# A change to a kernel

A Trainium2 kernel in raw Bass. Each change is traced through the code before it is run; then its result is given, and at the end why.

## The kernel

This version passes the check below. Parts that the changes do not touch are left out, as marked.

~~~python
import math
from contextlib import ExitStack
import numpy as np
import concourse.bass as bass
from concourse import mybir
P = 128
ALU = mybir.AluOpType
ACT = mybir.ActivationFunctionType
F32 = mybir.dt.float32
FR = mybir.dt.float32r
BF16 = mybir.dt.bfloat16
I32 = mybir.dt.int32
# ... lines 13 to 16 left out
class Turn:
    def __init__(self, i, c, u=2):
        self.i, self.c, self.u = i, c, u
    def plus(self, d):
        return Turn(self.i, self.c + d, self.u)
    def times(self, m, d=0):
        return self.i * (self.u * m) + (self.c * m + d)
    @property
    def n(self):
        return self.times(1)
# ... lines 27 to 31 left out
    def par(self):
# ... lines 33 to 36 left out
    def n_from(self, first):
        return not isinstance(self.i, int) or self.n >= first
    def within(self, end):
        return not isinstance(self.i, int) or 0 <= self.n < end
def xattn_ffn_kernel(nc, x, ctx_in, pos, Wq, Wkv, Wout, bout, Wg, W1, W2, W3, out):
    B, N, D = x.shape
    CD = ctx_in.shape[2]
    E, H, _ = W1.shape
    TOKENS = B * N
    T = TOKENS // P
    KC = D // P
    HEADS, HD = 32, 8
    RG = 4
    GH = 4
    GW = GH * HD
    TR = 4
# ... lines 53 to 55 left out
    RC = TOKENS + P
    NBLK = 2 * TOKENS // P + E - 1
    SPARE = E - 1
    NPAIR = T + 6
    RW = D + 1
    NOWHERE = 1 << 20
    assert N == 64 and P == 2 * N and T % 8 == 0 and CD == P and D == 2 * P
# ... lines 63 to 65 left out
    pos_rows = pos.rearrange("b n c -> (b n) c").rearrange("(t p) c -> p t c", p=P)
    routed = nc.dram_tensor("routed_rows", (E * RC + SPARE * P, RW), F32, kind="Internal").ap()
    results = nc.dram_tensor("result_rows", (2 * TOKENS, D), F32, kind="Internal").ap()
    with ExitStack() as es:
        def sb(name, shape, dt=F32):
            return es.enter_context(nc.sbuf_tensor(name, shape, dt))
        def sem(name):
            return es.enter_context(nc.semaphore(name))
        ps_s = es.enter_context(nc.psum_tensor("logit_banks", [P, RG * 512], F32))
        ps_qkv = es.enter_context(nc.psum_tensor("qkv_banks", [P, 1024], F32))
        ps_nd = es.enter_context(nc.psum_tensor("bank6", [P, 512], F32))
        ps_tr = es.enter_context(nc.psum_tensor("bank7", [P, 512], F32))
# ... lines 78 to 84 stand in the diff
        x_sb = sb("x_sb", [P, 2, D])
        ctx_sb = sb("ctx_sb", [P, 2, CD])
        xn = sb("xn", [P, 2, D])
        stats = sb("stats", [P, 2, 6])
        mv = sb("mv", [P, NPAIR, 2, 2])
        var_eps = sb("var_eps", [P, NPAIR, 2])
        rstd = sb("rstd", [P, NPAIR, 2])
        negmean = sb("negmean", [P, NPAIR, 2])
        bias = sb("bias", [P, NPAIR, 2])
        std1 = sb("std1", [P, NPAIR])
# ... lines 95 to 105 stand in the diff
        top8 = sb("top8", [P, T, 8])
        idx8 = sb("idx8", [P, 8], U32)
        onehot = sb("onehot", [P, 2, E])
        chosen = sb("chosen", [P, E], BF16)
        seen = sb("seen", [P, E], BF16)
        place = sb("place", [P, E])
        place2 = sb("place2", [P, 2, E])
        slots = sb("slots", [P, TR, 2], I32)
        ident = sb("ident", [P, P])
        tri = sb("tri", [P, P], BF16)
        ones_bf = sb("ones_bf", [P, P], BF16)
        mask32 = sb("mask32", [P, 32])
        mask = sb("mask", [P, GH])
# ... lines 119 to 126 stand in the diff
        iota_ei = sb("iota_ei", [P, E], I32)
        region = sb("region", [P, E])
# ... lines 129 to 136 stand in the diff
        wout_sb = sb("wout_sb", [P, KC, D + E])
        wg_raw = sb("wg_raw", [E, D])
        wg_sum = sb("wg_sum", [E, 1])
        wg_mean = sb("wg_mean", [E, 1])
        wg_c = sb("wg_c", [E, D])
        w12a = sb("w12a", [P, E, D])
        w12b = sb("w12b", [H - P, E, D])
        w12_hi = sb("w12_hi", [P, E, KC, 2 * H], FR)
        w3_raw = sb("w3_raw", [P, KC, E, HP + H2])
        w3_hi = sb("w3_hi", [P, E, 2, D], FR)
        cntf = sb("cntf", [1, E])
        nblk = sb("nblk", [1, E])
# ... lines 149 to 157 left out
        blk_first = sb("blk_first", [1, NBLK])
        blk_row = sb("blk_row", [1, NBLK])
        cnt_i = sb("cnt_i", [1, E], I32)
        row_i = sb("row_i", [1, NBLK], I32)
        RB = 8
        xb = sb("xb", [P, RB, RW])
        act_h = sb("act_h", [P, 2, H])
        gated = sb("gated", [P, 2, HP + H2])
        kqT_third = sb("kqT_third", [P, 512])
        blk_dest = sb("blk_dest", [P, RB], I32)
        wdiff = sb("wdiff", [P, T])
# ... lines 169 to 174 stand in the diff
            late = early("late", [P, 6144])
            mid = early("mid", [P, 4096])
            xT = early("xT", [P, TR, 3 * P])
        pT = late[:, 0:2048]
        vst = late[:, 2048:4096].rearrange("p (t v c) -> p t v c", t=2, c=32)
        qm = late[:, 4096:6144].rearrange("p (t c b h k) -> p t c b h k", t=2, c=KC, b=2, h=GH)
        km = mid[:, 0:1024].rearrange("p (c b h k) -> p c b h k", c=KC, b=2, h=GH)
# ... lines 182 to 188 stand in the diff
        x_hi = sb("x_hi", [P, 2, D], FR)
        x_lo = sb("x_lo", [P, 2, D], FR)
        h_hi = sb("h_hi", [P, 2, 2, P], FR)
        h_lo = sb("h_lo", [P, 2, 2, P], FR)
        wqk_in = sem("wqk_in")
        wqk_ready = sem("wqk_ready")
        pos_in = sem("pos_in")
        w_in = sem("w_in")
        wf1_in = sem("wf1_in")
        wf2_in = sem("wf2_in")
        wf3_in = sem("wf3_in")
        in_tile = [sem("in_even"), sem("in_odd")]
        pool_const = sem("pool_const")
        pool_step = sem("pool_step")
        dve_const = sem("dve_const")
        dve_step = sem("dve_step")
        rope_tables = sem("rope_tables")
        wt_done = sem("wt_done")
        waits_over = sem("waits_over")
        wt_hi = sem("wt_hi")
        wt_sb = sem("wt_sb")
        stats1_done, mv1_done, xn_done, xb_done = (sem(s) for s in ("stats1_done", "mv1_done", "xn_done", "xb_done"))
        eps_done, rstd_done, negmean_done, bias_done, std_done = (
            sem(s) for s in ("eps_done", "rstd_done", "negmean_done", "bias_done", "std_done"))
        xT_done, xT_sb, qk_done, v_done, v_sb = (sem(s) for s in ("xT_done", "xT_sb", "qk_done", "v_done", "v_sb"))
        rope_done, rot_done = sem("rope_done"), sem("rot_done")
# ... lines 215 to 220 stand in the diff
        rden_done, norm_done, out_done, x1_done = (sem(s) for s in ("rden_done", "norm_done", "out_done", "x1_done"))
        stats2_done, mv2_done = sem("stats2_done"), sem("mv2_done")
        x2c_done = sem("x2c_done")
        top_done, rank_done, rank_read, slot_done = (
            sem(s) for s in ("top_done", "rank_done", "rank_read", "slot_done"))
        route_step = sem("route_step")
        chosen_done = sem("chosen_done")
        scattered = [sem(f"scattered{n}") for n in range(TR)]
        spare_in = sem("spare_in")
        cnt_done, cnt_i_done, tab_step, row_done, pad_in, pad2_in = (
            sem(s) for s in ("cnt_done", "cnt_i_done", "tab_step", "row_done", "pad_in", "pad2_in"))
        blk_in = [sem(f"blk_in{n}") for n in range(RB)]
        bT_hi, hT_hi = sem("bT_hi"), sem("hT_hi")
        bT_done, bT_sb, h_done, silu_done, gated_done, hT_done, hT_sb, y_done, y_copied = (
            sem(s) for s in ("bT_done", "bT_sb", "h_done", "silu_done", "gated_done", "hT_done", "hT_sb",
                             "y_done", "y_copied"))
        y_out = [sem(f"y_out{n}") for n in range(RB)]
        dest_done = sem("dest_done")
        wdiff_done, wexp_done, wtop_done = sem("wdiff_done"), sem("wexp_done"), sem("wtop_done")
        wg_done, wg_sb = sem("wg_done"), sem("wg_sb")
# ... lines 241 to 247 stand in the diff
        NWB = NWT - 10
        wt_banks = [banks[0], banks[1], banks[2], banks[3]]
        ps_h, ps_y, ps_hT = banks[0:2], banks[2:4], banks[4:6]
        woutT, boutT = late[:, 0:512], late[:, 512:768]
        y_sb = w12a[:, 0:RB, :]
        y_in = mid[:].rearrange("p (v k a d) -> p v k a d", v=4, k=2, a=2)
        o_sb = late[:, 0:2048].rearrange("p (v a d) -> p v a d", v=4, a=2)
        y_half = rope_a[:].rearrange("p (a d) -> p a d", a=2)
        def weight_bank(n):
            if n < E * KC:
                return 1, n // KC, n % KC
# ... lines 259 to 262 left out
        def weight_copy(n):
# ... lines 264 to 269 left out
            first = 0 if kind == 1 else H
            hi = w12_hi[:, e, c, first:first + H]
            return hi, ps[:, 0:H], [(w12_lo[:, e, c, first:first + H], ps[:, 0:H], hi)]
# ... lines 273 to 276 left out
        def banks_of(t, slot):
            if not isinstance(t.i, int) or t.c < T:
                return range(0)
            k = (t.c - T) * 4 + slot
            return range(sum(SLOT_BANKS[:k]), sum(SLOT_BANKS[:k + 1]))
        block = es.enter_context(nc.Block())
        def apart(eng):
            eng.sem_inc(waits_over, 1)
        def wait_past(eng, semaphore, value):
            if not (isinstance(value, int) and value <= 0):
                eng.wait_ge(semaphore, value)
        def pipeline(body):
            def do(stage, t, *args):
                if t.within(T):
                    stage(t, *args)
            for c in range(-6, T + 4):
                body(do, Turn(0, c, TR))
        def blocks(eng, body, after, prepare=None):
            def do(stage, b):
                if b.within(NBLK):
                    stage(b)
# ... lines 298 to 301 left out
        def pad_experts(eng, first, padded):
            eng.wait_ge(cnt_i_done, 1)
            counts = [eng.alloc_register(f"count{first + n}") for n in range(E // 2)]
            eng.load(counts, cnt_i[0:1, first:first + E // 2])
            for n, reg in enumerate(counts):
                rows = eng.snap(reg, min_val=0, max_val=TOKENS)
                eng.dma_start(routed[bass.ds(rows + (first + n) * RC, P), :], pad_row[:]).then_inc(padded, 16)
# ... lines 309 to 316 left out
        def upto(value):
            return min(value, T) if isinstance(value, int) else value
        def upto2(value):
            return min(value, 2 * T) if isinstance(value, int) else value
        @block.sync
        def _(sp):
            def load_tile(t):
                wait_past(sp, xb_done, t.n - 1)
                wait_past(sp, xT_done, t.n - 1)
                sp.dma_start(x_sb[:, t.par, :], x_rows[bass.ds(t.times(P), P), :]).then_inc(in_tile[t.par], 16)
                sp.dma_start(ctx_sb[:, t.par, :], ctx_rows[bass.ds(t.times(P), P), :]).then_inc(in_tile[t.par], 16)
            load_tile(Turn(0, 0, TR))
            sp.dma_start(wg_raw[:], Wg).then_inc(wg_in, 16)
            sp.dma_start(wq_raw[:], Wq.rearrange("(c p) n -> p c n", p=P)).then_inc(wqk_in, 16)
            sp.dma_start(wkv_raw[:], Wkv).then_inc(wqk_in, 16)
            sp.dma_start(pos_sb[:], pos_rows).then_inc(pos_in, 16)
            load_tile(Turn(0, 1, TR))
# ... lines 334 to 339 left out
                    sp.dma_start(w12b[:], W1[:, P:H, :].rearrange("e h d -> h e d")).then_inc(wf1_in, 16)
                if c in (6, 8):
                    k = (c - 6) // 2
                    sp.dma_start(w3_raw[:, k, :, 0:H], W3[:, k * P:(k + 1) * P, :].rearrange("e p h -> p e h"))\
                        .then_inc(wf3_in, 16)
                    sp.dma_start(w3_raw[:, k, :, HP:HP + H - P],
                                 W3[:, k * P:(k + 1) * P, P:H].rearrange("e p h -> p e h")).then_inc(wf3_in, 16)
                if 10 <= c < 10 + SPARE:
                    r0 = E * RC + (c - 10) * P
                    sp.dma_start(routed[r0:r0 + P, :], pad_row[:]).then_inc(spare_in, 16)
            def send_max(t):
# ... lines 351 to 358 stand in the diff
                    do(load_tile, t.plus(6))
                if t.c == 2:
                    sp.wait_ge(pool_const, N_POOL_CONST)
                load_ffn(t.c)
            pipeline(body)
            sp.wait_ge(wt_done, E * KC)
            sp.dma_start(w12a[:], W2[:, 0:P, :].rearrange("e h d -> h e d")).then_inc(wf2_in, 16)
            sp.dma_start(w12b[:], W2[:, P:H, :].rearrange("e h d -> h e d")).then_inc(wf2_in, 16)
            pad_experts(sp, 0, pad_in)
            sp.wait_ge(row_done, 1)
            sp.wait_ge(pad_in, 16 * (E // 2))
            sp.wait_ge(pad2_in, 16 * (E // 2))
            sp.wait_ge(spare_in, 16 * SPARE)
            for par in range(TR):
                sp.wait_ge(scattered[par], 32 * (T // TR))
            def load_block(b):
# ... lines 375 to 378 left out
                row = sp.value_load(row_i[0:1, bass.ds(b.n, 1)], min_val=0, max_val=E * RC + (SPARE - 1) * P)
                sp.dma_start(xb[:, b.slot(RB), :], routed[bass.ds(row, P), :]).then_inc(blk_in[b.slot(RB)], 16)
# ... lines 381 to 391 left out
            with sp.Fori(1, T // 8) as i:
# ... lines 393 to 397 left out
        def _(pool):
            nc.gpsimd.memset(minus_half[:], -0.5).then_inc(pool_const, 1)
            nc.gpsimd.memset(ident[:], 0.0).then_inc(pool_step, 1)
            nc.gpsimd.memset(mask32[:], 1.0).then_inc(pool_step, 1)
            nc.gpsimd.memset(tri[:], 1.0).then_inc(pool_step, 1)
            nc.gpsimd.memset(pad_row[:], 0.0).then_inc(pool_step, 1)
            pool.wait_ge(pool_step, 4)
            nc.gpsimd.affine_select(out=ident[:], in_=ident[:], compare_op=ALU.not_equal, fill=1.0, base=0,
                                    pattern=[[-1, P]], channel_multiplier=1).then_inc(pool_const, 1)
            nc.gpsimd.affine_select(out=mask32[:], in_=mask32[:], compare_op=ALU.is_ge, fill=0.0, base=0,
                                    pattern=[[-4, 32]], channel_multiplier=1).then_inc(pool_step, 1)
            pool.wait_ge(pool_step, 5)
            nc.gpsimd.affine_select(out=mask32[:], in_=mask32[:], compare_op=ALU.is_ge, fill=0.0, base=3,
                                    pattern=[[4, 32]], channel_multiplier=-1).then_inc(pool_const, 1)
            nc.gpsimd.affine_select(out=tri[:], in_=tri[:], compare_op=ALU.is_gt, fill=0.0, base=0,
                                    pattern=[[1, P]], channel_multiplier=-1).then_inc(pool_const, 1)
# ... lines 414 to 419 stand in the diff
                j = t.c + 4
                kinds = slice(0 if t.plus(4).within(T) else 1, 2 if t.plus(-2).within(T) else 1)
                if kinds.start == 0:
                    pool.wait_ge(mv1_done, t.n + 5)
                if kinds.stop == 2:
                    pool.wait_ge(mv2_done, t.n - 1)
                nc.gpsimd.tensor_scalar(var_eps[:, j, kinds], mv[:, j, kinds, 1], EPS, None, ALU.add)\
                    .then_inc(eps_done, 1)
                nc.gpsimd.tensor_scalar(negmean[:, j, kinds], mv[:, j, kinds, 0], -1.0, None, ALU.mult)\
                    .then_inc(negmean_done, 1)
                pool.wait_ge(eps_done, j + 1)
                nc.gpsimd.tensor_tensor(rstd[:, j, kinds], var_eps[:, j, kinds], minus_half[:, kinds], ALU.pow)\
# ... lines 432 to 440 left out
            def normalise_x(t):
                pool.wait_ge(negmean_done, t.n + 1)
                wait_past(pool, xT_done, t.n - 1)
                nc.gpsimd.tensor_scalar(xn[:, t.par, :], x_sb[:, t.par, :], negmean[:, t.n, 0:1],
                                        rstd[:, t.n, 0:1], ALU.add, ALU.mult).then_inc(xn_done, 1)
            def add_bias(t):
                pool.wait_ge(w_in, 16 * N_W)
                nc.gpsimd.tensor_tensor(xres[:, bass.ds(t.n, 1), :].rearrange("p a d -> p (a d)"),
                                        x_sb[:, t.par, :], bout_sb[:], ALU.add).then_inc(xb_done, 1)
            def mask_keys(t):
                pool.wait_ge(kqT_sb, t.n + 1)
                wait_past(pool, s_done, t.n)
                for c in range(KC):
                    nc.gpsimd.tensor_tensor(
                        km[:, c], kqT(t)[:, KC + c].rearrange("p (b k) -> p b k", b=2).unsqueeze(2).broadcast_to(
                            [P, 2, GH, N]),
                        mask[:].unsqueeze(1).unsqueeze(3).broadcast_to([P, 2, GH, N]), ALU.mult).then_inc(km_done, 1)
            def scatter(t):
                pool.wait_ge(slot_done, t.n + 1)
                pool.wait_ge(x2c_done, t.n + 1)
                for k in range(2):
                    nc.gpsimd.indirect_dma_start(
                        routed[:, :], bass.IndirectOffsetOnAxis(ap=slots[:, t.slot(TR), k:k + 1], axis=0),
                        xs[:, t.slot(TR), k, :], None).then_inc(scattered[t.slot(TR)], 16)
# ... lines 465 to 468 left out
            pool.wait_ge(dve_const, N_DVE_CONST)
            def body(do, t):
                do(rotate, t.plus(2))
                if t.plus(4).within(T) or t.plus(-2).within(T):
# ... lines 473 to 478 left out
            def take_dest(b):
# ... lines 480 to 482 left out
                nc.gpsimd.tensor_copy(blk_dest[:, b.slot(RB):b.slot(RB) + 1], xb[:, b.slot(RB), D:RW])\
# ... lines 484 to 497 left out
        def _(dve):
            V = nc.vector
            def stats_of_x(t):
                dve.wait_ge(in_tile[t.par], t.half * 32 + 32)
                wait_past(dve, mv1_done, t.n)
                V.bn_stats(stats[:, 0, :], x_sb[:, t.par, :]).then_inc(stats1_done, 1)
# ... lines 504 to 506 left out
            def rope(t):
# ... lines 508 to 513 left out
                qk = ps_qkv[:].rearrange("p (x f) -> p x f", x=2)[:, :, 0:D]
# ... lines 515 to 517 left out
                for i in range(2):
                    sn = sin_t[:, t.n, i, :]
                    o = rope_b.rearrange("p (x s i h c) -> p x s i h c", x=2, s=2 * RG, i=2, c=4)[:, :, :, i]
                    q = qk.rearrange("p x (s i h c) -> p x s i h c", s=2 * RG, i=2, c=4)[:, :, :, 1 - i]
                    for x in range(2):
                        ins = V.tensor_tensor(
                            o[:, x], q[:, x],
                            sn.unsqueeze(1).unsqueeze(1).broadcast_to([P, 2 * RG, GH, 4]), ALU.mult)
                ins.then_inc(rope_done, 1)
            def keep_gate(t):
                dve.wait_ge(std_done, t.n + 1)
                dve.wait_ge(gate_w_sb, 2)
                V.scalar_tensor_tensor(gate_x[:, t.slot(TR + 1), :], ps_a, std1[:, t.n:t.n + 1], gate_b[:],
                                       ALU.mult, ALU.add).then_inc(gate_x_done, 1)
            def peak(t):
                dve.wait_ge(s_done, t.n + 1)
                for half in range(2):
# ... lines 535 to 540 stand in the diff
                V.reciprocal(rden[:], ps_nd[:, D:2 * D]).then_inc(rden_done, 1)
            def normalise_attn(t):
                dve.wait_ge(rden_done, t.n + 1)
                wait_past(dve, out_done, t.n)
                V.tensor_tensor(attnT[:], ps_nd[:, 0:D], rden[:], ALU.mult).then_inc(norm_done, 1)
            def row(t):
                return xres[:, bass.ds(t.n, 1), :].rearrange("p a d -> p (a d)")
            def residual(t):
                dve.wait_ge(out_done, t.n + 1)
                dve.wait_ge(xb_done, t.n + 1)
                V.tensor_tensor(row(t), ps_nd[:, 0:D], row(t), ALU.add).then_inc(x1_done, 1)
            def scores(t):
                dve.wait_ge(gate_x_done, t.n + 1)
                V.tensor_tensor(gate_s[:], ps_nd[:, D:D + E], gate_x[:, t.slot(TR + 1), :], ALU.add)\
                    .then_inc(gate_done, 1)
            def stats_of_x1(t):
                dve.wait_ge(x1_done, t.n + 1)
                wait_past(dve, mv2_done, t.n)
                V.bn_stats(stats[:, 1, :], row(t)).then_inc(stats2_done, 1)
# ... lines 560 to 566 left out
            def best_experts(t):
                dve.wait_ge(route_step, t.times(4, 1))
                V.max_index(idx8[:], top8[:, t.n, :], gate_s[:]).then_inc(route_step, 1)
            def mark_choices(t):
                dve.wait_ge(route_step, t.times(4, 2))
                V.tensor_tensor(onehot[:], iota_e[:].unsqueeze(1).broadcast_to([P, 2, E]),
                                idx8[:, 0:2].unsqueeze(2).broadcast_to([P, 2, E]), ALU.is_equal).then_inc(route_step, 1)
            def join_choices(t):
                dve.wait_ge(route_step, t.times(4, 3))
# ... lines 576 to 581 left out
                V.tensor_tensor(seen[:], seen[:], chosen[:], ALU.add).then_inc(chosen_done, 1)
            def select_places(t):
                dve.wait_ge(rank_read, t.n + 1)
                V.tensor_tensor(place2[:], onehot[:], place[:].unsqueeze(1).broadcast_to([P, 2, E]), ALU.mult)\
                    .then_inc(route_step, 1)
            def set_slots(t):
                dve.wait_ge(route_step, t.times(4, 4))
                wait_past(dve, scattered[t.slot(TR)], t.round(TR) * 32)
                with nc.allow_low_precision(reason="sums of one row number and zeros"):
                    V.tensor_reduce(slots[:, t.slot(TR), :], place2[:], AX_X, ALU.add).then_inc(slot_done, 1)
            steps = [0]
            def step(ins):
# ... lines 594 to 600 stand in the diff
            V.memset(w3_raw[:, :, :, HP + H - P:], 0.0).then_inc(dve_const, 1)
            V.memset(gated[:], 0.0).then_inc(dve_const, 1)
            V.memset(ones_bf[:], 1.0).then_inc(dve_const, 1)
            step(V.memset(ones_pair[:], 0.0))
            for par in range(2):
                for h in range(2):
# ... lines 607 to 612 stand in the diff
            V.tensor_scalar(region[:], iota_e[:], float(RC), None, ALU.mult).then_inc(dve_const, 1)
            V.tensor_copy(jrow[:], jrow_i[:]).then_inc(dve_const, 1)
            V.tensor_copy(dest[:], dest_i[:]).then_inc(dve_const, 1)
            def prepare():
                dve.wait_ge(wg_in, 16)
                step(V.tensor_reduce(wg_sum[:], wg_raw[:], AX_X, ALU.add))
                step(V.tensor_scalar(wg_mean[:], wg_sum[:], -1.0 / D, None, ALU.mult))
                V.tensor_scalar(wg_c[:], wg_raw[:], wg_mean[:, 0:1], None, ALU.add).then_inc(wg_centred, 1)
                dve.wait_ge(wqk_in, 32)
                def by_head(into, raw):
                    for c in range(2):
                        for i in range(2):
                            ins = V.tensor_copy(
                                into.rearrange("p (c r i x m) -> p c r i x m", c=2, r=RG, i=2, m=4)[:, c, :, i]
                                .rearrange("p r (y z) m -> p r y z m", y=2),
                                raw.rearrange("p (r y c z m i) -> p r y c z m i", r=RG, y=2, c=2, z=2, i=2)[
                                    :, :, :, c, :, :, i])
                    ins.then_inc(wqk_ready, 1)
                for c in range(KC):
                    by_head(wq_p[:, c, 0:D], wq_raw[:, c])
                by_head(wk_p[:], wkv_raw[:, 0:D])
                V.tensor_copy(wv_p[:].rearrange("p c (y x) -> p y c x", x=2 * HD),
                              wkv_raw[:, D:2 * D].rearrange("p (y c x) -> p y c x", c=2, x=2 * HD))\
                    .then_inc(wqk_ready, 1)
                dve.wait_ge(pos_in, 16)
                step(V.tensor_copy(ang[:, 0, :, :, 0], pos_sb[:]))
                step(V.tensor_scalar(ang[:, 0, :, :, 1], pos_sb[:], 10000.0 ** -0.5, None, ALU.mult))
                step(V.tensor_scalar(ang[:, 1], ang[:, 0], math.pi / 2, None, ALU.add))
                af = ang[:].rearrange("p a t c h -> p (a t c h)")
                step(V.tensor_scalar(turns[:], af, 1 / (2 * math.pi), MAGIC, ALU.mult, ALU.add))
                step(V.tensor_scalar(turns[:], turns[:], MAGIC, None, ALU.subtract))
                step(V.scalar_tensor_tensor(af, turns[:], -6.28125, af, ALU.mult, ALU.add))
                step(V.scalar_tensor_tensor(af, turns[:], -(2 * math.pi - 6.28125), af, ALU.mult, ALU.add))
# ... lines 646 to 648 left out
            def split_weights(which):
                for n in which:
                    if n == 0:
                        dve.wait_ge(pv_done, 2 * T)
                    dve.wait_ge(wt_hi, n + 1)
                    for lo, ps, hi in weight_copy(n)[2]:
                        ins = V.tensor_tensor(lo, ps, hi.bitcast(F32), ALU.subtract)
                    ins.then_inc(wt_sb, 1)
            def body(do, t):
                do(residual, t.plus(-2))
                do(scores, t.plus(-2))
                do(stats_of_x1, t.plus(-2))
                do(rope, t.plus(2))
# ... lines 662 to 667 stand in the diff
                do(join_choices, t.plus(-2))
                weights(t, 0)
                do(invert_sums, t.plus(-1))
                do(normalise_attn, t.plus(-1))
                do(place_tokens, t.plus(-2))
                do(select_places, t.plus(-2))
                weights(t, 1)
                do(set_slots, t.plus(-2))
                do(stats_of_x, t.plus(5))
                do(mean_of_x, t.plus(5))
                if is_first(t, 5):
                    prepare()
# ... lines 680 to 693 left out
            tab(V.tensor_scalar(nblk2[:], nblk[:], MAGIC, None, ALU.subtract))
# ... lines 695 to 705 left out
            tab(V.tensor_tensor(wdiff[:], top8[:, :, 1], top8[:, :, 0], ALU.subtract))
            V.tensor_tensor(wdiff[:], wdiff[:], rstd[:, 6:6 + T, 1], ALU.mult).then_inc(wdiff_done, 1)
            def gate(b):
                dve.wait_ge(silu_done, b.n + 1)
                wait_past(dve, hT_done, b.n - 1)
                V.tensor_tensor(gated[:, b.par, 0:H], act_h[:, b.par, :], ps_h[b.par][:, H:2 * H], ALU.mult)
                V.tensor_tensor(gated[:, b.par, HP:HP + H - P], act_h[:, b.par, P:H], ps_h[b.par][:, H + P:2 * H],
                                ALU.mult).then_inc(gated_done, 1)
            def split_hT(b):
                dve.wait_ge(hT_hi, b.n + 1)
                V.tensor_tensor(h_lo[:, b.par].rearrange("p c t -> p (c t)"), ps_hT[b.par][:, 0:2 * P],
                                h_hi[:, b.par].rearrange("p c t -> p (c t)").bitcast(F32), ALU.subtract).then_inc(hT_sb, 1)
            def split_xbT(b):
                dve.wait_ge(bT_hi, b.n + 1)
                V.tensor_tensor(x_lo[:, b.par, :], ps_tr[:, 0:D], x_hi[:, b.par, :].bitcast(F32), ALU.subtract).then_inc(bT_sb, 1)
# ... lines 721 to 748 left out
            with dve.Fori(1, T // 8) as i:
# ... lines 750 to 752 left out
        def _(act):
            S = nc.scalar
            def copy_xT(t):
                act.wait_ge(xT_done, t.n + 1)
                wait_past(act, v_done, t.n - TR + 1)
                S.activation(xT[:, t.slot(TR)], ps_tr[:, 0:3 * P], ACT.Copy).then_inc(xT_sb, 1)
            def copy_v(t):
                act.wait_ge(v_done, t.n + 1)
                wait_past(act, pv_done, t.times(2, -2))
                for c in range(2):
                    into = vst[64 * c:64 * c + 64, t.par].rearrange("p (j q) c -> p j q c", q=2)
# ... lines 764 to 767 left out
                ins.then_inc(v_sb, 1)
            def copy_kqT(t):
                act.wait_ge(kqT_done, t.n + 1)
                wait_past(act, st_done, t.times(2, -4))
                S.activation(kqT_ring[t.slot(3)], ps_tr[:], ACT.Copy).then_inc(kqT_sb, 1)
            def mask_queries(t):
                act.wait_ge(kqT_sb, t.n + 1)
                wait_past(act, st_done, t.times(2, -3))
                for h in range(GH):
                    ins = S.activation(qm[:, t.par, :, :, h, :],
                                       kqT(t)[:, 0:KC].rearrange("p c (b k) -> p c b k", b=2), ACT.Copy,
                                       scale=mask[:, h:h + 1])
# ... lines 780 to 786 stand in the diff
                wait_past(act, pv_done, t.times(2, half - 1))
                S.activation(pT[:, 1024 * half:1024 * half + 1024], ps_s[:, 1024 * half:1024 * half + 1024], ACT.Exp,
                             scale=SCALE).then_inc(exp_done, 1)
            def normalise_x1(t):
                act.wait_ge(bias_done, t.n + 1)
                wait_past(act, scattered[t.slot(TR)], t.round(TR) * 32)
                row = xres[:, bass.ds(t.n, 1), :].rearrange("p a d -> p (a d)")
                for k in range(2):
                    S.activation(xs[:, t.slot(TR), k, 0:D], row, ACT.Identity, bias=bias[:, t.n + 6, 1:2],
                                 scale=rstd[:, t.n + 6, 1:2])
                S.activation(xs[:, t.slot(TR), :, D:RW],
                             dest[:, bass.ds(t.n, 1), :].rearrange("p a k -> p (a k)").unsqueeze(2), ACT.Copy)\
# ... lines 799 to 806 left out
            def sines():
                act.wait_ge(rope_tables, 1)
                af = ang[:].rearrange("p a t c h -> p a t (c h)")
# ... lines 810 to 825 left out
            act.wait_ge(dve_const, N_DVE_CONST)
# ... lines 827 to 847 left out
            def copy_xbT(b):
                act.wait_ge(bT_done, b.n + 1)
                wait_past(act, h_done, b.n - 1)
                S.activation(x_hi[:, b.par, :], ps_tr[:, 0:D], ACT.Copy).then_inc(bT_hi, 1)
            def copy_hT(b):
                act.wait_ge(hT_done, b.n + 1)
                wait_past(act, y_done, b.n - 1)
                S.activation(h_hi[:, b.par].rearrange("p c t -> p (c t)"), ps_hT[b.par][:, 0:2 * P], ACT.Copy)\
                    .then_inc(hT_hi, 1)
            def copy_y(b):
                act.wait_ge(y_done, b.n + 1)
                wait_past(act, y_out[b.slot(RB)], b.round(RB) * 16)
                S.activation(y_sb[:, b.slot(RB), :], ps_y[b.par][:, 0:D], ACT.Copy).then_inc(y_copied, 1)
            def silu(b):
                act.wait_ge(h_done, b.n + 1)
                wait_past(act, gated_done, b.n - 1)
                S.activation(act_h[:, b.par, :], ps_h[b.par][:, 0:H], ACT.Silu).then_inc(silu_done, 1)
# ... lines 865 to 873 left out
            with act.Fori(0, T // 8) as i:
# ... lines 875 to 878 left out
            for u in range(4):
                act.wait_ge(o_stored[u], 16 * (T // 8))
        @block.tensor
        def _(pe):
            M = nc.tensor
            def transpose_x(t):
                pe.wait_ge(xn_done, t.n + 1)
                pe.wait_ge(in_tile[t.par], t.half * 32 + 32)
                wait_past(pe, xT_sb, t.n)
                wait_past(pe, kqT_sb, t.n - 1)
                for c in range(KC):
                    M.transpose(ps_tr[:, c * P:(c + 1) * P], xn[:, t.par, c * P:(c + 1) * P], ident[:])
                M.transpose(ps_tr[:, D:D + P], ctx_sb[:, t.par, :], ident[:]).then_inc(xT_done, 1)
            def project_k(t):
# ... lines 893 to 895 left out
                M.matmul(ps_k, xT[:, t.slot(TR), D:D + P], wk_p[:], start=True, stop=True)
            def project_q(t):
# ... lines 898 to 902 left out
                for c in range(KC):
                    ins = M.matmul(ps_qkv[:, 0:D + E], xT[:, t.slot(TR), c * P:(c + 1) * P], wq_p[:, c, :],
                                   start=(c == 0), stop=(c == KC - 1))
                ins.then_inc(qk_done, 1)
            def project_v(t):
# ... lines 908 to 910 left out
                for b in range(2):
                    for c in range(2):
                        ins = M.matmul(ps_v[64 * c:64 * c + 64, b * P:(b + 1) * P],
                                       xT[:, t.slot(TR), D + 64 * b:D + 64 * b + 64], wv_p[:, c, :],
                                       start=True, stop=True)
                ins.then_inc(v_done, 1)
            def transpose_kq(t):
                pe.wait_ge(rot_done, t.n + 1)
                pe.wait_ge(xT_sb, upto(t.n + 2))
                for x in range(4):
                    ins = M.transpose(ps_tr[:, x * P:(x + 1) * P], rot[:, x * P:(x + 1) * P], ident[:])
                ins.then_inc(kqT_done, 1)
            def logits(t):
                pe.wait_ge(km_done, t.times(KC, KC))
                wait_past(pe, exp_done, t.times(2, -2))
                for b in range(2):
                    for c in range(KC):
                        for r in range(RG):
                            rows = slice(32 * r, 32 * r + 32)
                            ins = M.matmul(banks[r][64 * c:64 * c + 64, b * D:(b + 1) * D],
                                           kqT(t)[rows, c, 64 * b:64 * b + 64],
# ... lines 932 to 940 stand in the diff
                for b in range(2):
                    for c in range(KC):
                        for r in range(RG):
                            rows = slice(32 * r, 32 * r + 32)
                            M.matmul(banks[r][64 * c:64 * c + 64, b * D:(b + 1) * D],
# ... lines 946 to 958 stand in the diff
                pe.wait_ge(exp_done, t.times(2, c + 1))
                if c == 0:
                    pe.wait_ge(v_sb, t.n + 1)
                    pe.wait_ge(gate_w_sb, 2)
                    wait_past(pe, x1_done, t.n)
                    wait_past(pe, gate_done, t.n)
                probs = pT.rearrange("p (r b h k) -> p r b h k", r=RG, b=2, k=N)
                for b in range(2):
                    for q in range(2):
                        for j in range(4):
                            r, y = 2 * c + j // 2, j % 2
                            M.matmul(ps_nd[32 * j:32 * j + 32, c * P + 64 * b:c * P + 64 * b + 64],
                                     vst[:, t.par, 16 * b + 4 * r + 2 * y + q, :], probs[:, r, b, 2 * y + q, :],
                                     start=(q == 0), stop=(q == 1))
                for q in range(2):
                    for j in range(4):
                        r, y = 2 * c + j // 2, j % 2
                        ins = M.matmul(ps_nd[32 * j:32 * j + 32, D + c * P:D + (c + 1) * P], ones_pair[:, q, :],
                                       probs[:, r, :, 2 * y + q, :], start=(q == 0), stop=(q == 1))
                ins.then_inc(pv_done, 1)
            def project_out(t):
                pe.wait_ge(norm_done, t.n + 1)
                for c in range(KC):
                    ins = M.matmul(ps_nd[:, 0:D + E], attnT[:, c * P:(c + 1) * P], wout_sb[:, c, :],
                                   start=(c == 0), stop=(c == KC - 1))
                ins.then_inc(out_done, 1)
            def rank(t):
# ... lines 986 to 990 left out
                M.matmul(ps_rank, tri[:], chosen[:], start=True, stop=False)
                M.matmul(ps_rank, ones_bf[:], seen[:], start=False, stop=True).then_inc(rank_done, 1)
            def weights(t, slot):
                transpose_weights(banks_of(t, slot))
            def transpose_weights(which):
                for n in which:
                    kind, e, c = weight_bank(n)
                    if n == 0:
                        pe.wait_ge(exp_done, 2 * T)
# ... lines 1000 to 1007 left out
                    if kind == 3:
                        for d in range(KC):
                            M.transpose(ps[:, d * P:(d + 1) * P], w3_raw[:, d, e, 0:P], ident[:])
                            ins = M.transpose(ps[:, D + d * P:D + (d + 1) * P], w3_raw[:, d, e, P:HP + H2], ident[:])
                    else:
                        M.transpose(ps[:, 0:P], w12a[:, e, c * P:(c + 1) * P], ident[:])
                        ins = M.transpose(ps[:, P:H], w12b[:, e, c * P:(c + 1) * P], ident[0:H - P, 0:H - P])
                    ins.then_inc(wt_done, 1)
            pe.wait_ge(pool_const, N_POOL_CONST)
            def transpose_wg():
                pe.wait_ge(wg_centred, 1)
                for c in range(KC):
                    ins = M.transpose(ps_nd[:, c * E:(c + 1) * E], wg_c[:, c * P:(c + 1) * P], ident[0:E, 0:E])
                ins.then_inc(wg_done, 1)
            def make_gate_weights():
                pe.wait_ge(wg_sb, 1)
                pe.wait_ge(w_in, 16 * N_W)
                for d in range(KC):
                    for f in range(KC):
                        ins = M.transpose(ps_nd[:, d * D + f * P:d * D + (f + 1) * P], wout_sb[:, f, d * P:(d + 1) * P],
                                          ident[:])
                ins.then_inc(wout_T, 1)
                pe.wait_ge(wout_T_sb, 1)
                for d in range(KC):
                    ins = M.transpose(ps_nd[:, d * P:(d + 1) * P], bout_sb[:, d * P:(d + 1) * P], ident[:])
                ins.then_inc(bout_T, 1)
                pe.wait_ge(bout_T_sb, 1)
                for f in range(KC):
                    for d in range(KC):
                        M.matmul(ps_nd[:, D + f * E:D + (f + 1) * E], woutT[:, d * D + f * P:d * D + (f + 1) * P],
                                 wq_p[:, d, D:D + E], start=(d == 0), stop=(d == KC - 1))
                for d in range(KC):
                    ins = M.matmul(ps_nd[:, D + 2 * E:D + 3 * E], boutT[:, d * P:(d + 1) * P], wq_p[:, d, D:D + E],
                                   start=(d == 0), stop=(d == KC - 1))
                ins.then_inc(gate_w, 1)
            pe.wait_ge(dve_const, N_DVE_CONST)
# ... lines 1044 to 1067 left out
            pe.wait_ge(chosen_done, T)
            pe.wait_ge(x1_done, T)
            M.matmul(ps_k[:, 0:E], ones_bf[:], seen[:], start=True, stop=True).then_inc(cnt_done, 1)
            def transpose_block(b):
                pe.wait_ge(blk_in[b.slot(RB)], b.round(RB) * 16 + 16)
                wait_past(pe, bT_sb, b.n)
                for c in range(KC):
                    ins = M.transpose(ps_tr[:, c * P:(c + 1) * P], xb[:, b.slot(RB), c * P:(c + 1) * P], ident[:])
# ... lines 1076 to 1078 left out
            def load_experts(first):
                count = min(RB + 2, NBLK - first) if isinstance(first, int) else RB + 2
                pe.load(ahead[:count], exp_i[0:1, bass.ds(first, count)])
                first_known[0] = first if isinstance(first, int) else 0
# ... lines 1083 to 1085 left out
            def hidden(b):
# ... lines 1087 to 1090 left out
                for n, (x, w, c) in enumerate(parts):
                    ins = M.matmul(ps_h[b.par][:, 0:2 * H], x[:, b.par, c * P:(c + 1) * P],
# ... lines 1093 to 1095 left out
            def transpose_hidden(b):
                pe.wait_ge(gated_done, b.n + 1)
                wait_past(pe, hT_sb, b.n - 1)
                M.transpose(ps_hT[b.par][:, 0:P], gated[:, b.par, 0:P], ident[:])
                M.transpose(ps_hT[b.par][:, P:2 * P], gated[:, b.par, P:HP + H2], ident[:]).then_inc(hT_done, 1)
            def result(b):
# ... lines 1102 to 1107 left out
                for n, (h, c, w) in enumerate(parts):
                    ins = M.matmul(ps_y[b.par][:, 0:D], h[:, b.par, c, :], w.rearrange("p a d -> p (a d)"),
# ... lines 1110 to 1125 left out
def kernel(**inputs):
# ... lines 1127 to 1132 left out
    for name in _INS:
        a = _np.ascontiguousarray(inputs[name])
        arrays[f"in_{name}_dram"] = a
        args.append(nc.dram_tensor(f"in_{name}_dram", a.shape, _mybir.dt.from_np(a.dtype), kind="ExternalInput").ap())
# ... lines 1137 to 1140 left out
~~~

## The check

Each version is built for the chip and then run in the instruction-level simulator with its race detector on. The run must end, and the outputs must be finite and agree with the reference within bounds. A version can fail by a data race, a semaphore race, a deadlock, NaN or inf, wrong values, a read of memory that it has not written, or a refusal by the build. The simulator fills memory that was never written with NaN and refuses most reads of bytes that still belong to an earlier tile.

## Change 1, to the kernel above

~~~diff
--- before.py
+++ after.py
@@ -78,7 +78,7 @@
         banks = [ps_s[:, n * 512:(n + 1) * 512] for n in range(RG)] + [ps_qkv[:, 0:512], ps_qkv[:, 512:1024],
                                                                        ps_nd, ps_tr]
         ps_q, ps_a, ps_rank = ps_qkv[:, 0:D], ps_qkv[:, D:D + E], ps_qkv[:, D + E:D + 2 * E]
-        ps_mT = ps_qkv[0:HEADS, D + 2 * E:D + 2 * E + P]
+        ps_mT = ps_qkv[0:2 * HEADS, D + 2 * E:D + 2 * E + P]
         ps_k, ps_v = ps_qkv[:, 512:768], ps_qkv[:, 768:1024]
         xres = sb("xres", [P, T, D])
         exp_i = sb("exp_i", [1, NBLK], I32)
@@ -95,11 +95,12 @@
         minus_half = sb("minus_half", [P, 2])
         rope_a = sb("rope_a", [P, 512])
         negmax = sb("negmax", [P, 2, HEADS])
-        mT = sb("mT", [HEADS, 2, P])
-        ones_row = sb("ones_row", [P, N])
+        split_max = sb("split_max", [P, 2, RG, 2, 8], FR)
+        mT = sb("mT", [2 * HEADS, 2, P])
+        ms = sb("ms", [P, 8 * N], FR)
+        halves = sb("halves", [P, P], FR)
         rden = sb("rden", [P, D])
         attnT = sb("attnT", [P, D])
-        xs = sb("xs", [P, TR, 2, RW])
         gate_x = sb("gate_x", [P, TR + 1, E])
         gate_s = sb("gate_s", [P, E])
         gate_b = sb("gate_b", [P, E])
@@ -119,8 +120,6 @@
         ones_pair = sb("ones_pair", [P, 2, 32])
         bout_sb = sb("bout_sb", [P, D])
         pos_sb = sb("pos_sb", [P, T, 2])
-        ang = sb("ang", [P, 2, T, 2, 2])
-        turns = sb("turns", [P, 2 * T * 4])
         cos_t = sb("cos_t", [P, T, 4])
         sin_t = sb("sin_t", [P, T, 2, 4])
         iota_e = sb("iota_e", [P, E])
@@ -129,8 +128,6 @@
         dest_i = sb("dest_i", [P, T, 2], I32)
         dest = sb("dest", [P, T, 2])
         pad_row = sb("pad_row", [P, RW])
-        wq_raw = sb("wq_raw", [P, KC, D])
-        wkv_raw = sb("wkv_raw", [P, 2 * D])
         wq_p = sb("wq_p", [P, KC, D + E])
         wk_p = sb("wk_p", [P, D])
         wv_p = sb("wv_p", [P, 2, P])
@@ -169,6 +166,14 @@
         wexp = sb("wexp", [P, T])
         wsum = sb("wsum", [P, T])
         wtop = sb("wtop", [P, 2, T])
+        with ExitStack() as startup:
+            def first(name, shape):
+                return startup.enter_context(nc.sbuf_tensor(name, shape, F32))
+            wq_raw = first("wq_raw", [P, KC, D])
+            wkv_raw = first("wkv_raw", [P, 2 * D])
+            ang = first("ang", [P, 2, T, 2, 2])
+            turns = first("turns", [P, 2 * T * 4])
+        xs = sb("xs", [P, TR, 2, RW])
         with ExitStack() as attention:
             def early(name, shape):
                 return attention.enter_context(nc.sbuf_tensor(name, shape, F32))
@@ -182,7 +187,6 @@
         kqT_ring = [mid[:, 1024:1536], mid[:, 1536:2048], kqT_third[:]]
         def kqT(t):
             return kqT_ring[t.slot(3)].rearrange("p (x n) -> p x n", x=4)
-        ms = mid[:, 2048:3072]
         rope_b, rot = mid[:, 3072:3584], mid[:, 3584:4096]
         w12_lo = sb("w12_lo", [P, E, KC, 2 * H], FR)
         w3_lo = sb("w3_lo", [P, E, D], FR)
@@ -215,6 +219,7 @@
         kqT_done, kqT_sb, km_done, qm_done = (sem(s) for s in ("kqT_done", "kqT_sb", "km_done", "qm_done"))
         s_done, max_done, mT_done, mT_sb, ms_in, st_done, exp_done, pv_done = (
             sem(s) for s in ("s_done", "max_done", "mT_done", "mT_sb", "ms_in", "st_done", "exp_done", "pv_done"))
+        max_hi, max_lo = sem("max_hi"), sem("max_lo")
         gate_x_done, gate_done = sem("gate_x_done"), sem("gate_done")
         wg_in, wg_centred, wout_T, wout_T_sb, bout_T, bout_T_sb, gate_w, gate_w_sb = (
             sem(s) for s in ("wg_in", "wg_centred", "wout_T", "wout_T_sb", "bout_T", "bout_T_sb", "gate_w", "gate_w_sb"))
@@ -241,7 +246,7 @@
         y_back = [sem(f"y_back{n}") for n in range(4)]
         half_done, o_done = sem("half_done"), sem("o_done")
         o_stored = [sem(f"o_stored{n}") for n in range(4)]
-        N_POOL_CONST, N_DVE_CONST, N_W = 9, 11, 2
+        N_POOL_CONST, N_DVE_CONST, N_W = 10, 11, 2
         NWT = 2 * E * KC + E
         SLOT_BANKS = (0, 4, 4, 0, 4, 4, 0, 0, 4, 4, 0, 0)
         NWA = sum(SLOT_BANKS)
@@ -351,8 +356,10 @@
                 sp.wait_ge(mT_sb, t.n + 1)
                 wait_past(sp, st_done, t.times(2))
                 for r in range(RG):
-                    sp.dma_start(ms[32 * r:32 * r + 1, :].rearrange("a (g n) -> a g n", n=P),
-                                 mT[8 * r:8 * r + 8, t.par, :]).then_inc(ms_in, 16)
+                    for c in range(2):
+                        row = 32 * r + 2 * c
+                        sp.dma_start(ms[row:row + 2, :].bitcast(F32).rearrange("s (g n) -> s g n", n=N),
+                                     mT[16 * r:16 * r + 16, t.par, N * c:N * c + N]).then_inc(ms_in, 16)
             def body(do, t):
                 do(send_max, t.plus(1))
                 if t.n_from(-4):
@@ -414,6 +421,8 @@
             nc.gpsimd.iota(dest_i[:], [[P, T], [TOKENS, 2]], base=0, channel_multiplier=1).then_inc(pool_const, 1)
             nc.gpsimd.iota(iota_ei[:], [[1, E]], base=0, channel_multiplier=0).then_inc(pool_const, 1)
             nc.gpsimd.iota(jrow_i[:], [[1, NBLK]], base=0, channel_multiplier=0).then_inc(pool_const, 1)
+            nc.gpsimd.memset(halves[:, 0:N].bitcast(F32), 0.0)
+            nc.gpsimd.memset(halves[:, N:P].bitcast(F32), 1.0).then_inc(pool_const, 1)
             nc.gpsimd.memset(pad_row[:, D:RW], float(NOWHERE)).then_inc(pool_const, 1)
             nc.gpsimd.memset(onesrow[:], 1.0).then_inc(pool_const, 1)
             def pair(t):
@@ -535,6 +544,14 @@
                     V.tensor_reduce(negmax[:, t.par, 16 * half:16 * half + 16],
                                     ps_s[:, 1024 * half:1024 * half + 1024].rearrange("p (h k) -> p h k", k=N),
                                     AX_X, ALU.max, negate=True).then_inc(max_done, 1)
+            def split_peak(t):
+                dve.wait_ge(max_done, t.times(2, 2))
+                wait_past(dve, mT_done, t.n - 1)
+                whole = negmax[:, t.par, :].rearrange("p (r g) -> p r g", r=RG)
+                V.tensor_copy(split_max[:, t.par, :, 0, :], whole).then_inc(max_hi, 1)
+                dve.wait_ge(max_hi, t.n + 1)
+                V.tensor_tensor(split_max[:, t.par, :, 1, :], whole, split_max[:, t.par, :, 0, :].bitcast(F32),
+                                ALU.subtract).then_inc(max_lo, 1)
             def invert_sums(t):
                 dve.wait_ge(pv_done, t.times(2, 2))
                 wait_past(dve, norm_done, t.n)
@@ -594,7 +611,6 @@
                 steps[0] += 1
                 ins.then_inc(dve_step, 1)
                 dve.wait_ge(dve_step, steps[0])
-            V.memset(ones_row[:], 1.0).then_inc(dve_const, 1)
             V.memset(vst, 0.0).then_inc(dve_const, 1)
             V.memset(seen[:], 0.0).then_inc(dve_const, 1)
             V.memset(w3_raw[:, :, :, H:HP], 0.0)
@@ -607,6 +623,10 @@
                     ins = V.memset(ones_pair[64 * h:64 * h + 64, par, 16 * h + 8 * par:16 * h + 8 * par + 8], 1.0)
             ins.then_inc(dve_const, 1)
             dve.wait_ge(pool_const, N_POOL_CONST)
+            for r in range(RG):
+                V.memset(halves[32 * r:32 * r + 2, 0:N].bitcast(F32), 1.0)
+                ins = V.memset(halves[32 * r:32 * r + 2, N:P].bitcast(F32), 0.0)
+            ins.then_inc(dve_const, 1)
             V.tensor_reduce(mask[:], mask32[:].rearrange("p (a h) -> p h a", h=GH), AX_X, ALU.add)\
                 .then_inc(dve_const, 1)
             step(V.tensor_copy(iota_e[:], iota_ei[:]))
@@ -662,6 +682,7 @@
                 do(mean_of_x1, t.plus(-2))
                 do(keep_gate, t.plus(2))
                 do(peak, t.plus(1))
+                do(split_peak, t.plus(1))
                 do(best_scores, t.plus(-2))
                 do(best_experts, t.plus(-2))
                 do(mark_choices, t.plus(-2))
@@ -780,7 +801,7 @@
                 ins.then_inc(qm_done, 1)
             def copy_mT(t):
                 act.wait_ge(mT_done, t.n + 1)
-                wait_past(act, ms_in, t.times(16 * RG, -16 * RG))
+                wait_past(act, ms_in, t.times(32 * RG, -32 * RG))
                 S.activation(mT[:, t.par, :], ps_mT, ACT.Copy).then_inc(mT_sb, 1)
             def exponential(t, half):
                 act.wait_ge(st_done, t.times(2, half + 1))
@@ -932,9 +953,10 @@
                                            km[rows, c, b].rearrange("p h k -> p (h k)"), start=True, stop=True)
                 ins.then_inc(s_done, 1)
             def transpose_max(t):
-                pe.wait_ge(max_done, t.times(2, 2))
+                pe.wait_ge(max_lo, t.n + 1)
                 wait_past(pe, mT_sb, t.n)
-                M.transpose(ps_mT, negmax[:, t.par, :], ident[:]).then_inc(mT_done, 1)
+                M.transpose(ps_mT, split_max[:, t.par].rearrange("p r s g -> p (r s g)").bitcast(F32), ident[:])\
+                    .then_inc(mT_done, 1)
             def shifted_logits(t):
                 pe.wait_ge(qm_done, t.n + 1)
                 pe.wait_ge(max_done, upto2(t.times(2, 4)))
@@ -946,13 +968,11 @@
                                      kqT(t)[rows, KC + c, 64 * b:64 * b + 64],
                                      qm[rows, t.par, c, b].rearrange("p h k -> p (h k)"),
                                      start=(b == 0), stop=False, skip_group_check=True)
-                pe.wait_ge(ms_in, t.times(16 * RG, 16 * RG))
+                pe.wait_ge(ms_in, t.times(32 * RG, 32 * RG))
                 for r in range(RG):
-                    row = slice(32 * r, 32 * r + 1)
-                    for c in range(KC):
-                        ins = M.matmul(banks[r][64 * c:64 * c + 64, :], ones_row[row, :],
-                                       ms[row, :].rearrange("p (g c k) -> p g c k", c=KC, k=N)[:, :, c, :],
-                                       start=False, stop=True, skip_group_check=True)
+                    rows = slice(32 * r, 32 * r + 4)
+                    ins = M.matmul(banks[r], halves[rows, :], ms[rows, :], start=False, stop=True,
+                                   skip_group_check=True)
                     if r % 2:
                         ins.then_inc(st_done, 1)
             def attend(t, c):
~~~

### Trace

**Step 1, the diff in order.**
- `ps_mT` grows from 32 to 64 partitions, same columns of bank 4.
- `split_max` [P,2,4,2,8] FR is new. `mT` becomes [64,2,128]. `ms` becomes its own [P,512] FR tensor. `halves` [P,128] FR is new. `ones_row` goes.
- `wq_raw`, `wkv_raw`, `ang` and `turns` move into a `startup` stack that closes before `xs` is allocated, so `xs` reuses their bytes.
- `ms` leaves `mid[:, 2048:3072]`.
- Semaphores `max_hi` and `max_lo` are new. `N_POOL_CONST` goes from 9 to 10.
- `send_max` issues 8 DMAs instead of 4. Pool and DVE fill `halves`. `split_peak` is new on DVE.
- The `ms_in` factors go from 16·RG to 32·RG. `transpose_max` waits on `max_lo`. The rank-1 products become one K=4 FR matmul per bank.

**Step 2, constant counts.** Printed Pool increments of `pool_const`: minus_half, ident, mask32, tri, dest_i, iota_ei, jrow_i, pad_row, onesrow make 9, and `halves` makes 10. DVE: vst, seen, w3_raw, gated, ones_bf, ones_pair, halves, mask, region, jrow, dest make 11. Both totals match. DVE waits `pool_const` 10 before touching `halves`; Pool's memsets come before its own `dve_const` wait, so there is no cycle.

**Step 3, contents of `halves`.** Pool writes columns 0:64 = 0 and 64:128 = 1 everywhere. Only the second memset increments. Does the first have to be finished too? The Trainium skill's GPSIMD page says each core starts N+1 after its share of N and that completion needs all eight cores, so the second's count covers the first on the same partitions. DVE then writes rows 32r and 32r+1 as 1 | 0. Rows 32r+2 and 32r+3 keep 0 | 1. PE reads after `dve_const` 11.

**Step 4, `split_peak`.** Tile 0: `peak` leaves `max_done` at 2 and `split_peak` waits 2. The copy writes the hi part, `max_hi` = 1 is awaited, and the subtraction writes lo and brings `max_lo` to 1. The views [P,4,8] match `whole`. For tile t the slot is reused after `mT_done >= t-1`, meaning transpose t-2 has finished. Tile 2 waits for 1, and tile T-1 for T-2. PE's transpose(t-2) needs `max_lo` t-1, already raised, so no loop arises from this pair.
`negmax` is now read by DVE only. `peak(t)` rewrites the parity slot that split t-2 read; split t-1, in between on DVE, waited for `mT_done >= t-2`, and DVE is a FIFO whose next operation starts after the drain. `peak(t)` itself first waits `s_done` t+1. The reads lie two operations sets earlier, and the `s_done` wait orders the write behind them.

**Step 5, transpose and bank 4.** The input is [128,64] with column 16r+8s+g; the output is [64,128], F32 on both sides, and the identity is F32. Could the extra quadrant 1 meet an unordered reader? `ps_q`, `ps_a` and `ps_rank` span all 128 partitions, so every pair that touches quadrant 1 already touched quadrant 0 under the same waits. The `project_q` and `rank` groups are issued without a break, so the transpose clears no open group's bits. `max_lo` t+1 implies `max_done` 2t+2, so the dropped wait is still covered.

**Step 6, DMA mapping.** For r=1, c=1: row = 34, destination rows 34 and 35 seen as [2,8,64], source `mT[16:32, par, 64:128]` as [16,64]. Source row 16+8s+g goes to row 34+s, group g. Both sides hold 1024 elements, walked in the same order. Partitions are stepped only by dim 0, so the layout is legal. Rows 32r to 32r+3 are all written for every r, leaving no unwritten row under the K=4 operand.

**Step 7, the product.** out[64c+key, 64g+n] = Σ halves·ms. For c=0 only rows 0 and 1 contribute, hi+lo of queries in half 0; for c=1 rows 2 and 3. `negmax` partition is (c, query) and g is (b,h); shifted logits have partition (c,key) and columns (b,h,query). They agree. Are the accumulate bits right? b=0, c=0 clears quadrants 0 and 1; b=0, c=1 clears 2 and 3; b=1 finds clear bits in its own columns and overwrites. All 512 columns × 128 partitions then have bits set, so `start=False` adds. Bank r receives only row tile r, hence no collision between row tiles. The output is 512 fp32, exactly one bank.

**Step 8, precision and dtype.** Hi and lo are both written as FR, the transpose passes fp32 bits, ACT copies F32, and the DMA is F32 to F32 with no cast, as required from SP. Multiplying by 0 or 1 keeps them. Even a small residue shifts all keys of a query alike and cancels in the softmax. `ms` and `halves` are FR tensors filled through a `bitcast(F32)` view; whether the builder demands an FR writer is something the Trainium skill does not say. The bit patterns are properly rounded either way. This remains the open build risk.

**Step 9, `ms_in`.** Eight DMAs × 16 = 128 = 32·RG. Tile 0: PE waits 128; tile 1: 256; last: 128T. `send_max(t)` waits `st_done` 2t, i.e. shifted_logits(t-1) complete, which itself waited 128t. Two tiles' DMAs are never in flight together, so no count is borrowed. That wait also protects the single `ms` buffer. `copy_mT(t)` waits 128(t-1), the DMAs of t-2, matching the parity slot. `st_done` still rises at r=1 and r=3.

**Step 10, overlay of `xs`.** `xs` is 4·2·257·4 = 8224 bytes. Startup is 2048+2048+32T+32T = 4096+64T, within 8224 up to T=64. T is not printed; `xres` alone takes 1024T bytes beside about 47 KB of `late`, `mid` and `xT`, which makes T=128 implausible.
Who writes `xs` first? ACT, in `normalise_x1(0)`, after `bias_done` 1. That follows Pool's x1 pair, `mv2_done`, and DVE's `residual(0)`, which needs attention of tile 0. `prepare()` is placed before that on DVE, with `wqk_in` 32 awaited, so the loads have landed and the raw reads precede `mv2_done`. `ang` is read by ACT in `sines`, earlier on the same FIFO and needed before rope. Every old access therefore precedes the new write, and no reader of the four names is printed after startup.

**Step 11, space and leftovers.** Additions are 512+2048+512 bytes; removals are 256 for `ones_row` and 4096+64T folded under `xs`. The total falls. `y_in` over `mid` loses a former neighbour only. `first` is local wherever reused.

**Step 12, weighing.** No fault was found. The riskiest new access is `xs` over the startup tensors, closed by `act.wait_ge(bias_done, t.n + 1)` behind the DVE chain; next is FR acceptance of `ms` and `halves` written as F32. The forecast is a pass, with a small chance of a build refusal.

Verdict before the run: it passes the check (chance of passing: 82 in 100).

### Result

The version passed the check. It also gave the right result on a Trainium2 chip.

## Why change 1 passed

A near version failed with a data race:

~~~text
RaceCondition: Serialization hazard (Pool instruction with Q7 core 2 writing SBUF partitions 32-47 then Pool instruction with Q7 core 0 writing SBUF partitions 32-47): the earlier instruction is Pool instruction #16 and engine Pool is only synchronized with Pool instructions through #12 when the current instruction issues; two Q7 cores both reading, or both writing, the same 16 SBUF partitions at the same time can corrupt data and hang the Pool engine (seen on trn2 hardware). Make the Pool engine wait for the earlier instruction's completion before it issues the current one.
Earlier instruction:
[cut]
~~~

From that version to this one:

~~~diff
--- before.py
+++ after.py
@@ -247,5 +247,5 @@
         half_done, o_done = sem("half_done"), sem("o_done")
         o_stored = [sem(f"o_stored{n}") for n in range(4)]
-        N_POOL_CONST, N_DVE_CONST, N_W = 10, 10, 2
+        N_POOL_CONST, N_DVE_CONST, N_W = 10, 11, 2
         NWT = 2 * E * KC + E
         SLOT_BANKS = (0, 4, 4, 0, 4, 4, 0, 0, 4, 4, 0, 0)
@@ -422,12 +422,6 @@
             nc.gpsimd.iota(iota_ei[:], [[1, E]], base=0, channel_multiplier=0).then_inc(pool_const, 1)
             nc.gpsimd.iota(jrow_i[:], [[1, NBLK]], base=0, channel_multiplier=0).then_inc(pool_const, 1)
-            for r in range(RG):
-                nc.gpsimd.memset(halves[32 * r:32 * r + 4, 0:N].bitcast(F32), 0.0)
-                nc.gpsimd.memset(halves[32 * r:32 * r + 4, N:P].bitcast(F32), 1.0).then_inc(pool_step, 1)
-            pool.wait_ge(pool_step, 5 + RG)
-            for r in range(RG):
-                nc.gpsimd.memset(halves[32 * r:32 * r + 2, 0:N].bitcast(F32), 1.0)
-                ins = nc.gpsimd.memset(halves[32 * r:32 * r + 2, N:P].bitcast(F32), 0.0)
-            ins.then_inc(pool_const, 1)
+            nc.gpsimd.memset(halves[:, 0:N].bitcast(F32), 0.0)
+            nc.gpsimd.memset(halves[:, N:P].bitcast(F32), 1.0).then_inc(pool_const, 1)
             nc.gpsimd.memset(pad_row[:, D:RW], float(NOWHERE)).then_inc(pool_const, 1)
             nc.gpsimd.memset(onesrow[:], 1.0).then_inc(pool_const, 1)
@@ -630,4 +624,8 @@
             ins.then_inc(dve_const, 1)
             dve.wait_ge(pool_const, N_POOL_CONST)
+            for r in range(RG):
+                V.memset(halves[32 * r:32 * r + 2, 0:N].bitcast(F32), 1.0)
+                ins = V.memset(halves[32 * r:32 * r + 2, N:P].bitcast(F32), 0.0)
+            ins.then_inc(dve_const, 1)
             V.tensor_reduce(mask[:], mask32[:].rearrange("p (a h) -> p h a", h=GH), AX_X, ALU.add)\
                 .then_inc(dve_const, 1)
~~~

The easiest place to break was filling `halves`. Its rows 32r to 32r+3 need different constants in their two pairs. In this version both Pool memsets, `halves[:, 0:N]` and `halves[:, N:P]`, start at partition 0, like the neighbouring `iota_ei` and `pad_row` writes, so each Q7 core stays on its own 16 partitions. The writes that start at 32r are on DVE, behind `dve.wait_ge(pool_const, N_POOL_CONST)` with the constant 10, and their own increment is in the DVE total of 11.

The near version put the offset memsets on Pool, for example `halves[32 * r:32 * r + 4, 0:N]`. Its message gives the deciding rule: two Q7 cores writing the same 16 partitions need a completion wait between them. For a start at 32, core 0 writes partitions 32-47; core 2 writes them in an operand that starts at 0. Its `pool.wait_ge(pool_step, 5 + RG)` came only after the first loop. Likely pair: a full-height Pool write just before the loop, such as the `iota_ei` iota, and the first memset at r=1. The message as shown here, cut short, does not name the lines, and it calls the hazard real on trn2.

The trace in hindsight. The forecast was right. Step 3 decided it: both Pool memsets cover all partitions, and DVE waits for `pool_const` 10. It never asked what an operand starting at partition 32r would do to the core map, so it closed the real risk only partly.

Step 4 is false where it says "next operation starts after the drain": the Trainium skill's VectorE page says an instruction that is not held starts earlier. The order for `negmax` comes from `s_done`: `logits(t)` waits `exp_done` 2t-2, which follows `transpose_max(t-2)` and so `max_lo` t-1.

The pass settles step 8's doubt only for these writers: the memsets of `halves` and the DMAs from `mT` into `ms`. Step 10 guessed at T, and its order for `xs` rested partly on left-out lines.

To carry over. When a change adds Pool writes whose operand starts at a partition other than 0, map the Q7 cores from that start and look for a completion wait after earlier Pool instructions in which another core writes the same 16 partitions.
